# A change to a kernel

A Trainium2 kernel in raw Bass. Each change is traced through the code before it is run; then its result is given, and at the end why.

## The inputs

The reference program's inputs, by name, type and shape:

~~~text
L0_attn_x: float32 [2, 1024, 128]
L0_attn_ln_w: float32 [128]
L0_attn_ln_b: float32 [128]
L0_attn_qkv_w: float32 [384, 128]
L0_attn_qkv_b: float32 [384]
L0_attn_out_w: float32 [128, 128]
L0_attn_out_b: float32 [128]
L0_ffn_w_gate: float32 [352, 128]
L0_ffn_w_up: float32 [352, 128]
L0_ffn_w_down: float32 [128, 352]
L1_attn_gamma: float32 [1, 1, 128]
L1_attn_beta: float32 [1, 1, 128]
L1_attn_w_qkv: float32 [128, 384]
L1_attn_w_out: float32 [128, 128]
L1_attn_b_out: float32 [128]
L1_ffn_router_w: float32 [160, 128]
L1_ffn_expert_bias: float32 [160]
L1_ffn_w_gate: float32 [160, 64, 128]
L1_ffn_w_down: float32 [160, 128, 64]
L1_ffn_w_gate_shared: float32 [64, 128]
L1_ffn_w_down_shared: float32 [128, 64]
~~~

## The kernel

This version passes the check below. Parts that the changes do not touch are left out, as marked.

~~~python
import concourse.bass as bass
from concourse import mybir
from contextlib import ExitStack
F32 = mybir.dt.float32
F32R = mybir.dt.float32r
F16 = mybir.dt.float16
BF16 = mybir.dt.bfloat16
I32 = mybir.dt.int32
ALU = mybir.AluOpType
ACT = mybir.ActivationFunctionType
AX = mybir.AxisListType
P = 128
def two_block_layer_kernel(
    nc, x, ln_w, ln_b, qkv_w, qkv_b, out_w, out_b, w_gate, w_up, w_down,
    gamma, beta, w_qkv1, w_out1, b_out1, router_w, expert_bias, e_gate, e_down,
    sh_gate, sh_down, out,
):
    B, N, D = x.shape
    T = B * N
    NT = T // P
    NB = N // P
    GT = 4
    NG = NT // GT
    CH = 512
    NC = T // CH
    CB = N // CH
    H0, HD0 = 16, 8
    HG = 4
    NHG = H0 // HG
    NBH = B * NHG
    SCALE0 = float(HD0) ** 0.5
    I0 = w_gate.shape[0]
    FP, FA = 88, I0 // 88
    BLK = 16
    GRID_MAX = 6.0
    MAGIC = 1.5 * 2.0 ** 22
    TIE_DOWN = 1.0 - 2.0 ** -22
    H1, HD1 = 4, 32
    SCALE1 = float(HD1) ** -0.5
    NE, INTER, _ = e_gate.shape
    NP = NE // 2
    ROUTED_SCALE = 2.5
    HALF = T // 2
    NE2 = NE - P
    EPS = 1e-5
    assert D == P and T % CH == 0 and P < NE <= 2 * P and 2 * INTER == P and HD1 * H1 == P
    es = ExitStack()
    with es:
        def sb(name, shape, dt, stack=es):
            return stack.enter_context(nc.sbuf_tensor(name, shape, dt))
        def sem(name):
            return es.enter_context(nc.semaphore(name))
        PS = es.enter_context(nc.psum_tensor("PS", [P, 8, 512], F32))
        def bank(k):
            return PS[:, k, :]
        ident = sb("ident", [P, P], F32)
        ident16 = sb("ident16", [P, P], F16)
        identr = sb("identr", [P, P], F32R)
        X = sb("X", [P, NT, D], F32)
        XN = sb("XN", [P, NT, D], F32)
        Hn = sb("Hn", [P, NT, D], F32)
        HT = sb("HT", [P, T], F32)
# ... lines 63 to 84 left out
        shdT = sb("shdT", [P, P], F32)
        ph0 = ExitStack()
        qkvT = sb("qkvT", [P, 3 * D], F32, ph0)
        ss = sb("ss", [P, 2, GT * 32], F32, ph0)
        rt = sb("rt", [P, 2, GT * 32], F32, ph0)
        rn = sb("rn", [P, 2, GT * 32], F32, ph0)
        rw = sb("rw", [P, GT * 32], F32, ph0)
        V = sb("V", [P, NBH, NB, HG * HD0], F32, ph0)
        QT = sb("QT", [P, NHG, N], F16, ph0)
        KT = sb("KT", [P, NHG, N], F16, ph0)
        VS = sb("VS", [P, 2, NB, HG, 32], F32, ph0)
        rden = sb("rden", [P, 2, GT * HG], F32, ph0)
        guT = sb("guT", [P, 2, I0], F32, ph0)
        qy = sb("qy", [P, GT * I0], F32, ph0)
        qe = sb("qe", [P, GT * I0], F32, ph0)
        qs = sb("qs", [P, 128], F32, ph0)
        qi = sb("qi", [P, 128], F32, ph0)
        K4 = sb("K4", [P, 2, GT, H0, 4, HD0], F16, ph0)
        gu_raw = sb("gu_raw", [FP, 2 * FA, D], F32, ph0)
        dn_raw = sb("dn_raw", [P, I0], F32, ph0)
        Gs = sb("Gs", [P, 2, I0], F32, ph0)
        pre = ExitStack()
        qkvw_raw = sb("qkvw_raw", [P, 3, D], F32, pre)
        outw_raw = sb("outw_raw", [P, D], F32, pre)
        QK0 = sb("QK0", [P, 2, GT * 32, HD0], F32, pre)
        pre.close()
        NE_SLOTS = 8
        E = sb("E", [P, NE_SLOTS, 1024], F32, ph0)
        OS = sb("OS", [P, 2, CH], F32, ph0)
        outT = sb("outT", [P, D], F32, ph0)
        AO = sb("AO", [P, B, NB, NHG, HG * HD0], F32, ph0)
        dnT = sb("dnT", [FP, FA, P], F32, ph0)
        pre = ExitStack()
        QK1 = sb("QK1", [P, 2, GT * 32, HD0], F32, pre)
        HL = sb("HL", [P, 2, GT, 2, H0, 2, HD0], F16, pre)
        Q4 = sb("Q4", [P, 2, GT, H0, 4, HD0], F16, pre)
        pre.close()
        HF = sb("HF", [P, NT, I0], F32, ph0)
        hT = sb("hT", [FP, 2, FA, P], F32, ph0)
        aoT = sb("aoT", [P, 2, P], F32, ph0)
        ph0.close()
        QK = [QK0[:, 0], QK0[:, 1], QK1[:, 0], QK1[:, 1]]
        XQ, XQT = Hn, HT
        SQ = [a[:, 0:GT * 32 * HD0].rearrange("p (h d) -> p h d", d=HD0) for a in (qy, qe)]
        ph1 = ExitStack()
        XH = sb("XH", [P, T], F32R, ph1)
        XL = sb("XL", [P, T], F32R, ph1)
        EK = sb("EK", [P, B, N], F32, ph1)
# ... lines 133 to 146 left out
        CWT = sb("CWT", [P, 2, T], F32, ph1)
        CWB = sb("CWB", [P, 2, 2, HALF], F32, ph1)
        SHS = sb("SHS", [P, 2, CH], F32, ph1)
# ... lines 150 to 155 left out
        SI = sb("SI", [P, 2, CH], F32, ph1)
        HM = sb("HM", [P, 4, CH], F32, ph1)
        HH = sb("HH", [P, 4, CH], F32R, ph1)
        HLo = sb("HLo", [P, 4, CH], F32R, ph1)
        MT = sb("MT", [P, T], F32, ph1)
        ph1.close()
        names = (
            "ident_dve bh_act bl_dve ld_x0 ld_x1 ld_x2 ld_x3 ld_attn ld_ffn ld_l1 consts "
            "wT_pe wT_act var_dve sd_act r1_dve xn_pool h_dve hT_pe hT_act qkv_pe qkv_act ss_dve rt_act k4_dve "
            "qkT_pe qkT_act qkT_dve fw_dve fw_pe fw_act xq_dve xqT_pe xqT_dve gu_pe silu_act hf_dve hq_dve "
            "vs_pool qk_pe exp_act av_pe oc_dve oT_pe ao_dve shd_zero "
            "ffT_pe ffT_act ff_pe x1_dve "
            "w2T_pe w2T_act xT_pe xH_act xL_dve h1_pe h1_act rt_pe pr_act cp_dve ct_pe ct_act "
# ... lines 169 to 172 left out
        S = {n: sem(n) for n in names}
        ld_x = [S[f"ld_x{g}"] for g in range(NG)]
        cw_dram = nc.dram_tensor("combine_weights", [NE, T], F32).ap()
# ... lines 176 to 181 left out
        def load_gate(eng, j, q):
            eng.dma_start(wg_raw[:, q, :], one(eg_v, j, "o p h -> (o p) h")).then_inc(S[f"wgl{q}"], 16)
        def load_down(eng, j, q):
            eng.dma_start(wd_raw[:, q, :].rearrange("p (e i) -> p e i", e=2),
                          one(ed_v, j, "o h e i -> (o h) e i")).then_inc(S[f"wdl{q}"], 16)
        def logits(r):
            return bank(4 + r % 2)[:, 0:2 * NE].rearrange("p (t e) -> p t e", t=2)
        def load_combine(eng, j, q, half):
            c = slice(HALF * half, HALF * half + HALF)
            for e in range(2):
                row = cw_dram[bass.ds(j * 2 + e, 1), c]
                eng.dma_start(CWB[INTER * e:INTER * e + INTER, q, half, :], row.broadcast_to([INTER, HALF]))\
                   .then_inc(S[f"cwl{q}{half}"], 16)
        def one(a, j, form):
            return a[bass.ds(j, 1)].rearrange(form)
        AHEAD = 4
        STEPS = 2 * NC
        def by_act(t):
            return min(t, GT) + max(t - GT + 1, 0) // 2
        def by_dve(t):
            return t - by_act(t)
        def by_act_tiles(t0, t1):
            return [t for t in range(t0, t1) if t < GT or t % 2 == 0]
        GRP = NHG * CB
        STEPS0 = GRP * NB
        @block.sync
        def _(sp):
            for g in range(NG):
                sp.dma_start(X[:, GT * g:GT * g + GT, :], x_t[:, GT * g:GT * g + GT, :]).then_inc(ld_x[g], 16)
            sp.dma_start(qkvw_raw[:, :, :], qkv_w.rearrange("(a p) h -> p a h", p=P)).then_inc(S["ld_attn"], 16)
            sp.dma_start(outw_raw[:, :], out_w).then_inc(S["ld_attn"], 16)
            for n, a in enumerate((ln_w, ln_b)):
                sp.dma_start(cols[:, n:n + 1], col(a)).then_inc(S["ld_attn"], 16)
            sp.dma_start(qkvb[:, :], qkv_b.partition_broadcast(P)).then_inc(S["ld_attn"], 16)
            sp.dma_start(outb[:, :], out_b.partition_broadcast(P)).then_inc(S["ld_attn"], 16)
            for n, a in enumerate((w_gate, w_up)):
                sp.dma_start(gu_raw[:, FA * n:FA * n + FA, :], a.rearrange("(a p) h -> p a h", p=FP))\
                  .then_inc(S["ld_ffn"], 16)
            sp.dma_start(dn_raw[:, :], w_down).then_inc(S["ld_ffn"], 16)
            for n, a in enumerate((gamma, beta)):
                sp.dma_start(cols[:, 2 + n:3 + n], a.rearrange("a b d -> d (a b)")).then_inc(S["ld_l1"], 16)
            sp.dma_start(outb1[:, :], b_out1.partition_broadcast(P)).then_inc(S["ld_l1"], 16)
            sp.dma_start(ebias[:, :], expert_bias.partition_broadcast(P)).then_inc(S["ld_l1"], 16)
            sp.dma_start(w1[:, :], w_qkv1).then_inc(S["ld_l1"], 16)
            sp.dma_start(wo1[:, :], w_out1).then_inc(S["ld_l1"], 16)
            sp.dma_start(rt_raw[:, :, :], router_w.rearrange("(a p) h -> p a h", p=80)).then_inc(S["ld_l1"], 16)
            sp.dma_start(shg_raw[:, :], sh_gate).then_inc(S["ld_l1"], 16)
            sp.dma_start(shd_raw[:, :], sh_down).then_inc(S["ld_l1"], 16)
            sp.wait_ge(S["x1_dve"], NT)
            for q in range(2):
                load_gate(sp, q, q)
                load_down(sp, q, q)
            for half in range(2):
                c = slice(HALF * half, HALF * half + HALF)
                sp.wait_ge(S["ct_act"], NT // 4 * (half + 1))
                sp.dma_start(cw_dram[0:P, c], CWT[:, 0, c]).then_inc(S[f"cws{half}"], 16)
                sp.dma_start(cw_dram[P:NE, c], CWT[0:NE2, 1, c]).then_inc(S[f"cws{half}"], 16)
            for half in range(2):
                sp.wait_ge(S[f"cws{half}"], 32)
                for q in range(2):
                    load_combine(sp, q, q, half)
            with sp.Fori(0, NP // 2 - 1) as i:
                for q in range(2):
                    j = i * 2 + (2 + q)
                    sp.wait_ge(S["wg_pe"], i * 2 + (1 + q))
                    load_gate(sp, j, q)
                    sp.wait_ge(S["m_dve"], i * STEPS + (NC * q + NC // 2))
                    load_combine(sp, j, q, 0)
                    sp.wait_ge(S["wg_pe"], i * 2 + (2 + q))
                    load_down(sp, j, q)
                    sp.wait_ge(S["m_dve"], i * STEPS + (NC * q + NC))
                    load_combine(sp, j, q, 1)
            for g in range(NG):
                sp.wait_ge(S["fo_dve"], g + 1)
                sp.dma_start(out_t[:, GT * g:GT * g + GT, :], X[:, GT * g:GT * g + GT, :]).then_inc(S["stored"], 16)
            sp.wait_ge(S["stored"], 16 * NG)
        @block.gpsimd
        def _(pool):
            nc.gpsimd.memset(ident[:, :], 0.0)
            pool.drain()
            nc.gpsimd.affine_select(out=ident[:, :], in_=ident[:, :], compare_op=ALU.not_equal, fill=1.0,
                                    base=0, pattern=[[-1, P]], channel_multiplier=1).then_inc(S["consts"], 1)
            nc.gpsimd.memset(shdT[:, :], 0.0).then_inc(S["shd_zero"], 1)
            nc.gpsimd.memset(VS[:, :, :, :, :], 0.0)
            pool.drain()
            nc.gpsimd.memset(VS[:, :, :, :, HD0:HD0 + 1], 1.0)
            def stage_v(n, s):
                nc.gpsimd.tensor_copy(
                    VS[:, s, :, :, 0:HD0],
                    V[:, n, :, :].rearrange("p k (c d) -> p k c d", c=HG)).then_inc(S["vs_pool"], 1)
            pool.wait_ge(S["qkv_act"], NB)
            pool.drain()
            for s in range(2):
                stage_v(s, s)
            pool.drain()
            for g in range(NG):
                pool.wait_ge(S["r1_dve"], g // CB + 1)
                for t in range(GT * g, GT * g + GT):
                    last = nc.gpsimd.tensor_scalar(XN[:, t, :], X[:, t, :], mv[:, t, 0:1], ir[:, 0, t:t + 1],
                                                   ALU.subtract, ALU.mult)
                last.then_inc(S["xn_pool"], 1)
            pool.wait_ge(S["qkv_act"], NT)
            for n in range(2, NBH):
                pool.wait_ge(S["av_pe"], CB * NB * (n - 1))
                stage_v(n, n % 2)
            pool.wait_ge(S["x1_dve"], NT)
            nc.gpsimd.memset(hmask[:, :], 0.0)
            nc.gpsimd.memset(SHS[:, :, :], 0.0)
            pool.drain()
            for h in range(H1):
                r = slice(HD1 * h, HD1 * h + HD1)
                last = nc.gpsimd.memset(hmask[r, r], 1.0)
            last.then_inc(S["hmask_pool"], 1)
            pool.drain()
            pool.wait_ge(S["ld_l1"], 16 * 9)
            pool.wait_ge(S["h_dve"], 2 * NG)
            nc.gpsimd.tensor_tensor(X[:, :, :], X[:, :, :], XN[:, :, :], ALU.add)
            pool.drain()
            nc.gpsimd.tensor_tensor(X[:, :, :], X[:, :, :], outb1[:, :].unsqueeze(1).broadcast_to([P, NT, D]),
                                    ALU.add).then_inc(S["res_pool"], 1)
        @block.scalar
        def _(act):
            def copy(dst, src):
                return nc.scalar.activation(dst, src, ACT.Copy)
            def roots(n, tiles):
                act.wait_ge(S["var_dve"], n)
                gs = slice(tiles[0], tiles[-1] + 1)
                nc.scalar.activation(sd[:, :, gs], ve[:, :, gs], ACT.Sqrt).then_inc(S["sd_act"], 1)
            def h_T(g):
                act.wait_ge(S["hT_pe"], g + 1)
                nc.scalar.activation(HT[:, CH * g:CH * g + CH], bank(2 + g % 2), ACT.Identity,
                                     bias=cols[:, 1:2], scale=cols[:, 0:1]).then_inc(S["hT_act"], 1)
            def heads(g):
                for j in range(GT):
                    t = GT * g + j
                    act.wait_ge(S["qkv_pe"], t + 1)
                    src = bank(4 + t % 2)
                    qk = src[:, 0:2 * D].rearrange("p (h d) -> p h d", d=HD0)
                    copy(QK[g][:, 32 * j:32 * j + 32, :], qk)
                    nc.scalar.activation(SQ[g % 2][:, 32 * j:32 * j + 32, :], qk, ACT.Square)
                    copy(V[:, NHG * (t // NB):NHG * (t // NB) + NHG, t % NB, :], src[:, 2 * D:3 * D].rearrange("p (n w) -> p n w", n=NHG))\
                        .then_inc(S["qkv_act"], 1)
            roots(1, range(NB))
# ... lines 325 to 335 left out
            heads(1)
            h_T(3)
            def head_roots(g):
                act.wait_ge(S["ss_dve"], g + 1)
                nc.scalar.activation(rt[:, g % 2, :], ss[:, g % 2, :], ACT.Sqrt).then_inc(S["rt_act"], 1)
            def head_T(t):
                k = t % NB
                act.wait_ge(S["qkT_pe"], t + 1)
                src = bank(6 + t % 2).bitcast(F16).rearrange("p (w n t) -> p w n t", w=2, n=NHG)
                copy(KT[:, :, P * k:P * k + P], src[:, 1, :, :])
                copy(QT[:, :, P * k:P * k + P], src[:, 0, :, :]).then_inc(S["qkT_act"], 1)
            def exponentials(b):
                for st in range(STEPS0 * b, STEPS0 * b + STEPS0):
                    for u in range(2):
                        if st >= NE_SLOTS // 2:
                            act.wait_ge(S["av_pe"], st - NE_SLOTS // 2 + 1)
                        act.wait_ge(S["qk_pe"], 2 * st + u + 1)
                        nc.scalar.activation(E[:, (2 * st + u) % NE_SLOTS, :], PS[:, 2 * u:2 * u + 2, :], ACT.Exp,
                                             scale=SCALE0).then_inc(S["exp_act"], 1)
            head_roots(0)
            head_roots(1)
            heads(2)
            heads(3)
            act.wait_ge(S["w2T_pe"], 1)
            copy(rT[:, :], bank(0)[:, 0:NE])
            copy(shgT[:, :], bank(0)[:, NE:NE + INTER])
            act.wait_ge(S["shd_zero"], 1)
            copy(shdT[0:INTER, :], bank(0)[0:INTER, 256:256 + P]).then_inc(S["w2T_act"], 1)
            for t in by_act_tiles(0, NB):
                head_T(t)
            for g in (2, 3):
# ... lines 367 to 382 left out
            def x_T(g):
                act.wait_ge(S["xT_pe"], g + 1)
                copy(XH[:, CH * g:CH * g + CH], bank(2)).then_inc(S["xH_act"], 1)
                act.wait_ge(S["h1_pe"], g + 1)
                nc.scalar.activation(HT[:, CH * g:CH * g + CH], bank(3), ACT.Identity,
                                     bias=cols[:, 3:4], scale=cols[:, 2:3]).then_inc(S["h1_act"], 1)
            def probabilities(r):
                act.wait_ge(S["rt_pe"], r + 1)
                if r >= 2:
                    act.wait_ge(S["cp_dve"], r - 1)
                nc.scalar.activation(pr[:, r % 2, :, :], logits(r), ACT.Sigmoid).then_inc(S["pr_act"], 1)
# ... lines 394 to 398 left out
            for t in range(NT):
# ... lines 400 to 403 left out
                copy(aoT[:, t % 2, :], bank(6 + t % 2)[:, 0:P]).then_inc(S["ffT_act"], 1)
                if t % GT == 1 and t > GT:
                    roots(B + t // GT, range(t // GT * GT - GT, t // GT * GT))
                if t % GT == 0 and t >= 2 * GT:
# ... lines 408 to 410 left out
            def by_expert(r):
                act.wait_ge(S["ct_pe"], r + 1)
                c = slice(2 * P * r, 2 * P * r + 2 * P)
                copy(CWT[:, 0, c], bank(7)[:, 0:2 * P])
                copy(CWT[0:NE2, 1, c], bank(7)[0:NE2, 2 * P:4 * P]).then_inc(S["ct_act"], 1)
            def q1(c, k):
                act.wait_ge(S["q_pe"], c + 1)
                copy(Q1[:, CH * c:CH * c + CH], bank(k)).then_inc(S["q_act"], 1)
            def v1(g, k):
                act.wait_ge(S["v_pe"], g + 1)
                copy(V1[:, GT * g:GT * g + GT, :], bank(k).rearrange("p (t n) -> p t n", t=GT)).then_inc(S["v_act"], 1)
            def exp_k(b):
                act.wait_ge(S["km_dve"], b + 1)
                nc.scalar.activation(EK[:, b, :], PS[:, 0:CB, :], ACT.Exp,
                                     bias=kmax[:, b:b + 1], accum_out=ksum[:, b:b + 1]).then_inc(S["ek_act"], 1)
            def exp_T(g, k):
                act.wait_ge(S["ekT_pe"], g + 1)
                copy(EKt[:, GT * g:GT * g + GT, :], bank(k).rearrange("p (t n) -> p t n", t=GT))\
                    .then_inc(S["ekT_act"], 1)
            def shared(c):
                act.wait_ge(S["sh_pe"], max(2 * c, 1))
                nc.scalar.activation(SHS[0:INTER, c % 2, :], bank(4 + c % 2)[0:INTER, :], ACT.Silu).then_inc(S["sh_act"], 1)
# ... lines 433 to 466 left out
            def w_high(n, what, q, at_bank):
                act.wait_ge(S["wg_pe"], n)
                for dst, at in what:
                    last = copy(dst[:, q[at], :], bank(6 + at_bank)[:, P * at:P * at + P])
                last.then_inc(S["wgh_act"], 1)
            def silu(slot, count):
                act.wait_ge(S["g_pe"], count + 1)
                nc.scalar.activation(SI[:, slot % 2, :], bank(4 + slot % 2), ACT.Silu).then_inc(S["s_act"], 1)
            def high(slot, count):
                act.wait_ge(S["m_dve"], count + 1)
                copy(HH[:, slot % 4, :], HM[:, slot % 4, :]).then_inc(S["hi_act"], 1)
# ... lines 478 to 485 left out
            def expert_steps(i, last):
                for s in range(STEPS):
                    if not (last and s + AHEAD - 1 >= STEPS):
                        silu(s + AHEAD - 1, i * STEPS + (s + AHEAD - 1))
                    if not (last and s + AHEAD - 2 >= STEPS):
                        high(s + AHEAD - 2, i * STEPS + (s + AHEAD - 2))
                    q = s // NC
                    if s % NC == 0 and not (last and q == 1):
                        what = ((wdH, 1),) if last else ((wgH, 0), (wdH, 1))
                        w_high(i * 2 + (3 + q), what, (q, 1 - q), q)
# ... lines 496 to 498 left out
            for c in range(NC):
                act.wait_ge(S["d_pe"], NC * (NP - 1) + c + 1)
                copy(MT[:, CH * c:CH * c + CH], bank(c)).then_inc(S["mt_act"], 1)
        @block.vector
        def _(dve):
            TT, TS, STT = nc.vector.tensor_tensor, nc.vector.tensor_scalar, nc.vector.scalar_tensor_tensor
            def norm_stats(tiles):
                gs = slice(tiles[0], tiles[-1] + 1)
                for t in tiles:
                    if t % GT == 0:
                        dve.wait_ge(ld_x[t // GT], 16)
                    nc.vector.bn_stats(stats[:, t, :], X[:, t, :])
                dve.drain()
                for t in tiles:
                    nc.vector.bn_aggr(mv[:, t, :], stats[:, t, :])
                dve.drain()
                nc.vector.tensor_scalar_add(ve[:, 0, gs], mv[:, gs, 1], EPS)
                TS(ve[:, 1, gs], mv[:, gs, 1], 1.0 + EPS, EPS * EPS, ALU.mult, ALU.add).then_inc(S["var_dve"], 1)
            def inverse_root(dst, root, square, tmp):
                nc.vector.reciprocal(dst, root)
                dve.drain()
                TT(tmp, dst, dst, ALU.mult)
                dve.drain()
                TT(tmp, tmp, square, ALU.mult)
                dve.drain()
                TS(tmp, tmp, -0.5, 1.5, ALU.mult, ALU.add)
                dve.drain()
                TT(dst, dst, tmp, ALU.mult)
                dve.drain()
            def norm_roots(n, tiles):
                gs = slice(tiles[0], tiles[-1] + 1)
                dve.wait_ge(S["sd_act"], n)
                inverse_root(ir[:, :, gs], sd[:, :, gs], ve[:, :, gs], nt[:, :, gs])
            def norm(dst, n, t):
                return TS(dst[:, t, :], X[:, t, :], mv[:, t, 0:1], ir[:, n, t:t + 1], ALU.subtract, ALU.mult)
            def quantise(dst, src, parts, blocks):
                y = qy[0:parts, 0:blocks * BLK].rearrange("p (b k) -> p b k", k=BLK)
                e = qe[0:parts, 0:blocks * BLK].rearrange("p (b k) -> p b k", k=BLK)
# ... lines 537 to 556 left out
                dve.drain()
                return TT(dst, y, s.unsqueeze(2).broadcast_to(wide), ALU.mult)
            dve.wait_ge(S["consts"], 1)
            nc.vector.tensor_copy(ident16[:, :], ident[:, :])
            nc.vector.tensor_copy(identr[:, :], ident[:, :]).then_inc(S["ident_dve"], 1)
            for b in range(B):
                norm_stats(range(NB * b, NB * b + NB))
# ... lines 564 to 573 left out
            def square_sums(g):
                dve.wait_ge(S["qkv_act"], GT * (g + 1))
                nc.vector.tensor_reduce(ss[:, g % 2, :], SQ[g % 2], AX.X, ALU.add)
                dve.drain()
                nc.vector.tensor_scalar_max(ss[:, g % 2, :], ss[:, g % 2, :], 1e-24).then_inc(S["ss_dve"], 1)
            def split_heads(g):
                dve.wait_ge(S["rt_act"], g + 1)
                qk = QK[g][:, :, :]
                inverse_root(rn[:, g % 2, :], rt[:, g % 2, :], ss[:, g % 2, :], rw[:, :])
                TT(qk, qk, rn[:, g % 2, :].unsqueeze(2).broadcast_to([P, GT * 32, HD0]), ALU.mult)
                dve.drain()
                hl = HL[:, g % 2, :, :, :, :, :].rearrange("p t w h s d -> p (t w h) s d")
                nc.vector.tensor_copy(hl[:, :, 0, :], qk)
                dve.drain()
                TT(hl[:, :, 1, :], qk, hl[:, :, 0, :], ALU.subtract)
                dve.drain()
            def head_rows(g):
                for j in range(GT):
                    src = HL[:, g % 2, j, 0, :, :, :].rearrange("p h s d -> p h (s d)")
                    nc.vector.tensor_copy(Q4[:, g % 2, j, :, :, :].rearrange("p h (u s) d -> p h u (s d)", u=2),
                                          src.unsqueeze(2).broadcast_to([P, H0, 2, 2 * HD0]))
                    for part in range(2):
                        src = HL[:, g % 2, j, 1, :, part, :].unsqueeze(2).broadcast_to([P, H0, 2, HD0])
                        last = nc.vector.tensor_copy(K4[:, g % 2, j, :, 2 * part:2 * part + 2, :], src)
                last.then_inc(S["k4_dve"], 1)
            def head_T(t):
                k = t % NB
                dve.wait_ge(S["qkT_pe"], t + 1)
                src = bank(6 + t % 2).bitcast(F16).rearrange("p (w n t) -> p w n t", w=2, n=NHG)
                nc.vector.tensor_copy(KT[:, :, P * k:P * k + P], src[:, 1, :, :])
                nc.vector.tensor_copy(QT[:, :, P * k:P * k + P], src[:, 0, :, :]).then_inc(S["qkT_dve"], 1)
            def divide(m):
                b, n, c = m // GRP, m // CB % NHG, m % CB
                dve.wait_ge(S["oT_pe"], m + 1)
                src = bank(6 + m % 2).rearrange("p (t c w) -> p (t c) w", t=GT, c=HG)
                nc.vector.reciprocal(rden[:, m % 2, :], src[:, :, HD0])
                dve.drain()
                dst = AO[:, b, GT * c:GT * c + GT, n, :].rearrange("p t (c d) -> p t c d", c=HG)
                src = src.rearrange("p (t c) w -> p t c w", c=HG)
                rd = rden[:, m % 2, :].rearrange("p (t c) -> p t c", c=HG)
                TT(dst, src[:, :, :, 0:HD0], rd.unsqueeze(3).broadcast_to([P, GT, HG, HD0]),
                   ALU.mult).then_inc(S["ao_dve"], 1)
            def output(m):
                dve.wait_ge(S["av_pe"], NB * (m + 1))
                if m >= 2:
                    dve.wait_ge(S["oT_pe"], m - 1)
                nc.vector.tensor_copy(OS[:, m % 2, :], bank(4 + m % 2)).then_inc(S["oc_dve"], 1)
                if m % GRP >= 1:
                    divide(m - 1)
                if m % GRP == GRP - 1:
                    divide(m)
            def quantise_weights():
                dve.wait_ge(S["ld_ffn"], 48)
                gu = gu_raw[:, :, :].rearrange("p a (b k) -> p (a b) k", k=BLK)
                quantise(gu, gu, FP, 2 * FA * D // BLK).then_inc(S["fw_dve"], 1)
                dve.drain()
                dn = dn_raw[:, :].rearrange("p (b k) -> p b k", k=BLK)
                quantise(dn, dn, P, I0 // BLK).then_inc(S["fw_dve"], 1)
                dve.drain()
            def quantise_x(g):
                dve.wait_ge(S["hT_pe"], NG)
                dve.wait_ge(S["xn_pool"], g + 1)
                v = [a[:, GT * g:GT * g + GT, :].rearrange("p t (b k) -> p (t b) k", k=BLK) for a in (XQ, XN)]
                quantise(v[0], v[1], P, GT * D // BLK).then_inc(S["xq_dve"], 1)
                dve.drain()
            def quantise_hidden(g):
                dve.drain()
                v = HF[:, GT * g:GT * g + GT, :].rearrange("p t (b k) -> p (t b) k", k=BLK)
                quantise(v, v, P, GT * I0 // BLK).then_inc(S["hq_dve"], 1)
            def residual():
                dve.drain()
                TT(X[:, :, :], X[:, :, :], XN[:, :, :], ALU.add)
                dve.drain()
                TT(X[:, :, :], X[:, :, :], outb[:, :].unsqueeze(1).broadcast_to([P, NT, D]), ALU.add)
            def second_heads(g):
                split_heads(g)
                head_rows(g)
# ... lines 651 to 666 left out
            for g in range(NG):
                quantise_x(g)
                output(3 + g)
            for m in range(3 + NG, GRP):
                output(m)
            def x_T(g):
                dve.wait_ge(S["xqT_pe"], g + 1)
                nc.vector.tensor_copy(XQT[:, CH * g:CH * g + CH], bank(3 + g % 3)).then_inc(S["xqT_dve"], 1)
            for g in range(NG):
                x_T(g)
# ... lines 677 to 691 left out
            def x1(t):
                dve.wait_ge(S["ff_pe"], t + 1)
                TT(X[:, t, :], X[:, t, :], bank(t % 2)[:, 0:D], ALU.add).then_inc(S["x1_dve"], 1)
            def norms(tiles):
                for t in tiles:
                    norm(XN, 0, t)
                    last = norm(Hn, 1, t)
                if t % GT == GT - 1:
                    last.then_inc(S["h_dve"], 1)
            def x_low(g):
                dve.wait_ge(S["xH_act"], g + 1)
                c = slice(CH * g, CH * g + CH)
                TT(XL[:, c], bank(2), XH[:, c].bitcast(F32), ALU.subtract).then_inc(S["xL_dve"], 1)
# ... lines 705 to 741 left out
            def k_max(b):
                dve.wait_ge(S["k_pe"], CB * (b + 1))
                nc.vector.tensor_reduce(kmax[:, b:b + 1], PS[:, 0:CB, :], AX.XY, ALU.max, negate=True)\
                    .then_inc(S["km_dve"], 1)
            def context(b):
                dve.wait_ge(S["cx_pe"], b + 1)
                TT(ctxs[:, b, :], bank(2 + b)[:, 0:P], hmask[:, :], ALU.mult).then_inc(S["cx_dve"], 1)
            def mixed(b):
                dve.wait_ge(S["mix_pe"], b + 1)
                TS(mix[:, b, :], bank((6, 2)[b])[:, 0:P], krec[:, b:b + 1], None, ALU.mult).then_inc(S["mix_dve"], 1)
# ... lines 752 to 771 left out
            def w_low(n, what, q, at_bank):
                dve.wait_ge(S["wgh_act"], n)
                for dst, hi, at in what:
                    last = TT(dst[:, q[at], :], bank(6 + at_bank)[:, P * at:P * at + P], hi[:, q[at], :].bitcast(F32),
                              ALU.subtract)
                last.then_inc(S["wgl_dve"], 1)
            def weigh(slot, count, loaded):
                q, half, c = slot // NC % 2, slot // 2 % 2, slot % 2
                dve.wait_ge(S["s_act"], count + 1)
                if c == 0:
                    dve.wait_ge(S[f"cwl{q}{half}"], loaded)
                TT(HM[:, slot % 4, :], SI[:, slot % 2, :], CWB[:, q, half, CH * c:CH * c + CH], ALU.mult)\
                    .then_inc(S["m_dve"], 1)
            def low(slot, count):
                dve.wait_ge(S["hi_act"], count + 1)
                TT(HLo[:, slot % 4, :], HM[:, slot % 4, :], HH[:, slot % 4, :].bitcast(F32), ALU.subtract)\
                    .then_inc(S["lo_dve"], 1)
# ... lines 789 to 794 left out
            def expert_steps(i, last):
                for s in range(STEPS):
                    if not (last and s + AHEAD - 1 >= STEPS):
                        n = s + AHEAD - 1
                        weigh(n, i * STEPS + n, i * 32 + 32 * (1 + n // STEPS))
                    if not (last and s + AHEAD - 2 >= STEPS):
                        low(s + AHEAD - 2, i * STEPS + (s + AHEAD - 2))
                    q = s // NC
                    if s % NC == 0 and not (last and q == 1):
                        what = ((wdL, wdH, 1),) if last else ((wgL, wgH, 0), (wdL, wdH, 1))
                        w_low(i * 2 + (3 + q), what, (q, 1 - q), q)
            with dve.Fori(0, NP // 2 - 1) as i:
                expert_steps(i, False)
            expert_steps(NP // 2 - 1, True)
            dve.wait_ge(S["res_pool"], 1)
            for g in range(NG):
# ... lines 811 to 814 left out
        def _(pe):
            MM, TR = nc.tensor.matmul, nc.tensor.transpose
            pe.wait_ge(S["consts"], 1)
            pe.wait_ge(S["ld_attn"], 96)
            for a in range(3):
                last = TR(bank(0)[:, P * a:P * a + P], qkvw_raw[:, a, :], ident[:, :])
            last.then_inc(S["wT_pe"], 1)
            TR(bank(1)[:, 0:P], outw_raw[:, :], ident[:, :]).then_inc(S["wT_pe"], 1)
            def h_T(g):
                pe.wait_ge(S["h_dve"], g + 1)
                if g >= 2:
                    pe.wait_ge(S["hT_act"], g - 1)
                for j in range(GT):
                    last = TR(bank(2 + g % 2)[:, P * j:P * j + P], Hn[:, GT * g + j, :], ident[:, :])
                last.then_inc(S["hT_pe"], 1)
            def qkv(g):
                pe.wait_ge(S["hT_act"], g + 1)
                for j in range(GT):
                    t = GT * g + j
                    if t >= 2:
                        pe.wait_ge(S["qkv_act"], t - 1)
                    o = bank(4 + t % 2)[:, 0:3 * D]
                    MM(o, HT[:, P * t:P * t + P], qkvT[:, :], start=True, stop=False)
                    for part in range(2):
                        last = MM(o, identr[:, :], qkvbr[:, part, :], start=False, stop=(part == 1))
                    last.then_inc(S["qkv_pe"], 1)
            def heads_T(t):
                g, j = t // GT, t % GT
                pe.wait_ge(S["k4_dve"], g + 1)
                if t >= 2 and t - 2 in by_act_tiles(0, NT):
                    pe.wait_ge(S["qkT_act"], by_act(t - 1))
                elif t >= 2:
                    pe.wait_ge(S["qkT_dve"], by_dve(t - 1))
                dst = bank(6 + t % 2).bitcast(F16)
                for n in range(NHG):
                    hs = slice(HG * n, HG * n + HG)
                    q = Q4[:, g % 2, j, hs, :, :].rearrange("p c s d -> p (c s d)")
                    k = K4[:, g % 2, j, hs, :, :].rearrange("p c s d -> p (c s d)")
                    TR(dst[:, P * n:P * n + P], q, ident16[:, :])
                    last = TR(dst[:, P * (NHG + n):P * (NHG + n + 1)], k, ident16[:, :])
                last.then_inc(S["qkT_pe"], 1)
            def scores(st, u):
                n, c, k = st // (CB * NB) % NHG, st // NB % CB, st % NB
                if st >= 1:
                    pe.wait_ge(S["exp_act"], 2 * st + u - 1)
                for h in range(2 * u, 2 * u + 2):
                    r = slice(32 * h, 32 * h + 32)
                    last = MM(bank(h), KT[r, n, P * k:P * k + P], QT[r, n, CH * c:CH * c + CH],
                              start=True, stop=True)
                last.then_inc(S["qk_pe"], 1)
            def values(st):
                m, k = st // NB, st % NB
                s = m // CB % 2
                pe.wait_ge(S["exp_act"], 2 * st + 2)
                if st % (CB * NB) == 0:
                    pe.wait_ge(S["vs_pool"], m // CB + 1)
                if k == 0 and m >= 2:
                    pe.wait_ge(S["oc_dve"], m - 1)
                for c in range(HG):
                    e = E[:, (2 * st + c // 2) % NE_SLOTS, CH * (c % 2):CH * (c % 2) + CH]
                    last = MM(PS[32 * c:32 * c + 32, 4 + m % 2, :], VS[:, s, k, c, :], e,
                              start=(k == 0), stop=(k == NB - 1), skip_group_check=True)
                last.then_inc(S["av_pe"], 1)
            def out_T(m):
                pe.wait_ge(S["oc_dve"], m + 1)
                if m >= 2:
                    pe.wait_ge(S["ao_dve"], m - 1)
                for j in range(GT):
                    last = TR(bank(6 + m % 2)[:, P * j:P * j + P], OS[:, m % 2, P * j:P * j + P], ident[:, :])
                last.then_inc(S["oT_pe"], 1)
            LAG = 2
            def attention(b):
                st0, st1 = STEPS0 * b, STEPS0 * b + STEPS0
                for st in range(st0, st1):
                    scores(st, 0)
                    if st >= st0 + LAG:
                        values(st - LAG)
                    scores(st, 1)
                    if st % NB == LAG + 2 and st > st0 + NB:
                        out_T(st // NB - 1)
                for st in range(st1 - LAG, st1):
                    values(st)
                out_T(st1 // NB - 1)
            h_T(0)
            h_T(1)
            pe.wait_ge(S["wT_act"], 2)
            pe.wait_ge(S["ident_dve"], 1)
            pe.wait_ge(S["bl_dve"], 1)
            qkv(0)
            h_T(2)
            qkv(1)
            h_T(3)
            qkv(2)
            qkv(3)
            pe.wait_ge(S["ld_l1"], 16 * 9)
            for a in range(2):
                TR(bank(0)[:, 80 * a:80 * a + 80], rt_raw[:, a, :], ident[0:80, 0:80])
            TR(bank(0)[:, NE:NE + INTER], shg_raw[:, :], ident[0:INTER, 0:INTER])
            TR(bank(0)[0:INTER, 256:256 + P], shd_raw[:, :], ident[:, :]).then_inc(S["w2T_pe"], 1)
            for t in range(NB):
                heads_T(t)
            pe.wait_ge(S["w2T_act"], 1)
            pe.wait_ge(S["qkT_act"], by_act(NB))
            pe.wait_ge(S["qkT_dve"], by_dve(NB))
            pe.wait_ge(S["qkv_act"], NT)
            attention(0)
            pe.wait_ge(S["exp_act"], 2 * STEPS0)
            pe.wait_ge(S["ao_dve"], GRP)
            pe.wait_ge(S["fw_dve"], 1)
            for w in range(2):
                for a in range(FA):
                    last = TR(bank(w)[:, FP * a:FP * a + FP], gu_raw[:, FA * w + a, :], ident[0:FP, 0:FP])
            last.then_inc(S["fw_pe"], 1)
            pe.wait_ge(S["fw_dve"], 2)
            pe.wait_ge(S["hT_act"], NG)
            for a in range(FA):
                last = TR(bank(2)[0:FP, P * a:P * a + P], dn_raw[:, FP * a:FP * a + FP], ident[:, :])
            last.then_inc(S["fw_pe"], 1)
            for g in range(NG):
# ... lines 934 to 936 left out
                for j in range(GT):
                    last = TR(bank(3 + g % 3)[:, P * j:P * j + P], XQ[:, GT * g + j, :], ident[:, :])
                last.then_inc(S["xqT_pe"], 1)
            pe.wait_ge(S["fw_act"], 2)
            for t in range(NT):
                if t <= 1:
                    pe.wait_ge(S["xqT_dve"], 1 if t == 0 else NG)
                if t >= 3:
                    pe.wait_ge(S["hf_dve"], t - 2)
                for w in range(2):
                    last = MM(bank(2 * (t % 3) + w)[:, 0:I0], XQT[:, P * t:P * t + P], guT[:, w, :],
                              start=True, stop=True)
                last.then_inc(S["gu_pe"], 1)
                if t < NB:
# ... lines 951 to 955 left out
            pe.wait_ge(S["hq_dve"], NG)
            pe.wait_ge(S["ao_dve"], 2 * GRP)
            def ff_T(t):
                if t >= 2:
                    pe.wait_ge(S["ffT_act"], t - 1)
                for a in range(FA):
                    TR(bank(4 + t % 2)[0:FP, P * a:P * a + P], HF[:, t, FP * a:FP * a + FP], ident[:, :])
                b, k = t // NB, t % NB
                TR(bank(6 + t % 2)[:, 0:P], AO[:, b, k, :, :].rearrange("p n w -> p (n w)"), ident[:, :])\
                    .then_inc(S["ffT_pe"], 1)
            def ff_mm(t):
                pe.wait_ge(S["ffT_act"], t + 1)
                if t >= 2:
                    pe.wait_ge(S["x1_dve"], t - 1)
                for a in range(FA):
                    MM(bank(t % 2)[:, 0:D], hT[:, t % 2, a, :], dnT[:, a, :], start=(a == 0), stop=False)
                MM(bank(t % 2)[:, 0:D], aoT[:, t % 2, :], outT[:, :], start=False, stop=True)\
                    .then_inc(S["ff_pe"], 1)
# ... lines 974 to 1010 left out
            def combine_T(r):
                pe.wait_ge(S["cp_dve"], r + 1)
                if r >= 1:
                    pe.wait_ge(S["ct_act"], r)
                for t in range(2):
                    w = cw[:, r % 2, t, :]
                    TR(bank(7)[:, P * t:P * t + P], w[:, 0:P], ident[:, :])
                    last = TR(bank(7)[0:NE2, P * (2 + t):P * (3 + t)], w[:, P:NE], ident[:, :])
                last.then_inc(S["ct_pe"], 1)
            def k_T(b):
                for c in range(CB):
                    n = CB * b + c
                    MM(bank(c), w1[:, D:2 * D], HT[:, CH * n:CH * n + CH], start=True, stop=True)\
                        .then_inc(S["k_pe"], 1)
            def q_T(c, k):
                MM(bank(k), w1[:, 0:D], HT[:, CH * c:CH * c + CH], start=True, stop=True).then_inc(S["q_pe"], 1)
            def v_tiles(g, k):
                for j in range(GT):
                    t = GT * g + j
                    last = MM(bank(k)[:, P * j:P * j + P], HT[:, P * t:P * t + P], w1[:, 2 * D:3 * D],
                              start=True, stop=True)
                last.then_inc(S["v_pe"], 1)
            def exp_T(g, k):
                for j in range(GT):
                    n = GT * (g % CB) + j
                    last = TR(bank(k)[:, P * j:P * j + P], EK[:, g // CB, P * n:P * n + P], ident[:, :])
                last.then_inc(S["ekT_pe"], 1)
            def context(b):
                for k in range(NB):
                    t = NB * b + k
                    last = MM(bank(2 + b)[:, 0:P], V1[:, t, :], EKt[:, t, :], start=(k == 0), stop=(k == NB - 1))
                last.then_inc(S["cx_pe"], 1)
            def mix_w(b):
                pe.wait_ge(S["cx_dve"], b + 1)
                MM(bank((6, 2)[b])[:, 0:P], ctxs[:, b, :], wo1[:, :], start=True, stop=True).then_inc(S["mix_pe"], 1)
            def shared_gate(c):
                if c >= 2:
                    pe.wait_ge(S["sh_act"], c - 1)
                o, c = bank(4 + c % 2)[0:INTER, :], slice(CH * c, CH * c + CH)
                MM(o, shgTr[:, 0, :], XH[:, c], start=True, stop=False)
                MM(o, shgTr[:, 0, :], XL[:, c], start=False, stop=False)
                MM(o, shgTr[:, 1, :], XH[:, c], start=False, stop=True).then_inc(S["sh_pe"], 1)
            pe.wait_ge(S["bl_dve"], 2)
            route(0)
# ... lines 1055 to 1102 left out
            for c in range(NC):
                pe.wait_ge(S["mix_dve"], c // CB + 1)
                MM(bank(c), mix[:, c // CB, :], Q1[:, CH * c:CH * c + CH], start=True, stop=False,
                   skip_group_check=True)
            combine_T(6)
            combine_T(7)
            def weights_T(gate_q, down_q, loads, at_bank):
                gate_n, down_n = loads
                last = None
                o = bank(6 + at_bank)
                if gate_q is not None:
                    pe.wait_ge(S[f"wgl{gate_q}"], gate_n)
                    last = TR(o[:, 0:P], wg_raw[:, gate_q, :], ident[:, :])
                if down_q is not None:
                    pe.wait_ge(S[f"wdl{down_q}"], down_n)
                    last = TR(o[:, P:2 * P], wd_raw[:, down_q, :], ident[:, :])
                last.then_inc(S["wg_pe"], 1)
            weights_T(0, 0, (16, 16), 0)
            for c in range(NC):
                pe.wait_ge(S["sh_act"], c + 1)
                MM(bank(c), shdT[:, :], SHS[:, c % 2, :], start=False, stop=False,
                   skip_group_check=True).then_inc(S["sh_pe"], 1)
                if c + 2 < NC:
                    shared_gate(c + 2)
            def gate(slot, count, q):
                if count is not None:
                    pe.wait_ge(S["s_act"], count)
                c = slice(CH * (slot % NC), CH * (slot % NC) + CH)
                o = bank(4 + slot % 2)
                MM(o, wgH[:, q, :], XH[:, c], start=True, stop=False)
                MM(o, wgH[:, q, :], XL[:, c], start=False, stop=False)
                MM(o, wgL[:, q, :], XH[:, c], start=False, stop=True).then_inc(S["g_pe"], 1)
            def down(slot, count, q, stop):
                pe.wait_ge(S["lo_dve"], count + 1)
                o, s = bank(slot % NC), slot % 4
                MM(o, wdH[:, q, :], HH[:, s, :], start=False, stop=False, skip_group_check=True)
                MM(o, wdH[:, q, :], HLo[:, s, :], start=False, stop=False, skip_group_check=True)
                MM(o, wdL[:, q, :], HH[:, s, :], start=False, stop=stop, skip_group_check=True)\
                    .then_inc(S["d_pe"], 1)
# ... lines 1142 to 1147 left out
            def expert_steps(i, last):
                for s in range(STEPS):
                    q, c = s // NC, s % NC
                    if c == 0:
                        pe.wait_ge(S["wgl_dve"], i * 2 + (2 + q))
                    down(s, i * STEPS + s, q, last and q == 1)
                    if c == 0 and not (last and q == 1):
                        weights_T(None if last else q, 1 - q, (i * 16 + 32, i * 16 + 16 * (1 + q)), q)
                    if not (last and s + AHEAD >= STEPS):
                        gate(s + AHEAD, i * STEPS + (s + AHEAD - 1), (s + AHEAD) // NC % 2)
# ... lines 1158 to 1166 left out
_INS = ['L0_attn_x', 'L0_attn_ln_w', 'L0_attn_ln_b', 'L0_attn_qkv_w', 'L0_attn_qkv_b', 'L0_attn_out_w',
# ... lines 1168 to 1170 left out
_OUTS = [((2, 1024, 128), 'float32')]
def kernel(**inputs):
# ... lines 1173 to 1178 left out
    for name in _INS:
        a = _np.ascontiguousarray(inputs[name])
        arrays[f"in_{name}_dram"] = a
        args.append(nc.dram_tensor(f"in_{name}_dram", a.shape, _mybir.dt.from_np(a.dtype), kind="ExternalInput").ap())
    for i, (shape, dtype) in enumerate(_OUTS):
        dt = _mybir.dt.from_np(_np.dtype(dtype))
        args.append(nc.dram_tensor(f"out_{i}_dram", shape, dt, kind="ExternalOutput").ap())
# ... lines 1186 to 1190 left out
~~~

## The check

Each version is built for the chip and then run in the instruction-level simulator with its race detector on. The run must end, and the outputs must be finite and agree with the reference within bounds. A version can fail by a data race, a semaphore race, a deadlock, NaN or inf, wrong values, a read of memory that it has not written, or a refusal by the build. The simulator fills memory that was never written with NaN and refuses most reads of bytes that still belong to an earlier tile.

## Change 1, to the kernel above

~~~diff
--- before.py
+++ after.py
@@ -24,6 +24,7 @@
     CH = 512
     NC = T // CH
     CB = N // CH
+    HQ = CH // 2
     H0, HD0 = 16, 8
     HG = 4
     NHG = H0 // HG
@@ -350,7 +351,7 @@
                         if st >= NE_SLOTS // 2:
                             act.wait_ge(S["av_pe"], st - NE_SLOTS // 2 + 1)
                         act.wait_ge(S["qk_pe"], 2 * st + u + 1)
-                        nc.scalar.activation(E[:, (2 * st + u) % NE_SLOTS, :], PS[:, 2 * u:2 * u + 2, :], ACT.Exp,
+                        nc.scalar.activation(E[:, (2 * st + u) % NE_SLOTS, :], PS[:, 0:HG, HQ * u:HQ * u + HQ], ACT.Exp,
                                              scale=SCALE0).then_inc(S["exp_act"], 1)
             head_roots(0)
             head_roots(1)
@@ -857,10 +858,11 @@
                 n, c, k = st // (CB * NB) % NHG, st // NB % CB, st % NB
                 if st >= 1:
                     pe.wait_ge(S["exp_act"], 2 * st + u - 1)
-                for h in range(2 * u, 2 * u + 2):
+                q0 = CH * c + HQ * u
+                for h in range(HG):
                     r = slice(32 * h, 32 * h + 32)
-                    last = MM(bank(h), KT[r, n, P * k:P * k + P], QT[r, n, CH * c:CH * c + CH],
-                              start=True, stop=True)
+                    last = MM(bank(h)[:, HQ * u:HQ * u + HQ], KT[r, n, P * k:P * k + P], QT[r, n, q0:q0 + HQ],
+                              start=True, stop=True, skip_group_check=True)
                 last.then_inc(S["qk_pe"], 1)
             def values(st):
                 m, k = st // NB, st % NB
@@ -871,7 +873,8 @@
                 if k == 0 and m >= 2:
                     pe.wait_ge(S["oc_dve"], m - 1)
                 for c in range(HG):
-                    e = E[:, (2 * st + c // 2) % NE_SLOTS, CH * (c % 2):CH * (c % 2) + CH]
+                    sl = 2 * st % NE_SLOTS
+                    e = E[:, sl:sl + 2, HQ * c:HQ * c + HQ]
                     last = MM(PS[32 * c:32 * c + 32, 4 + m % 2, :], VS[:, s, k, c, :], e,
                               start=(k == 0), stop=(k == NB - 1), skip_group_check=True)
                 last.then_inc(S["av_pe"], 1)
~~~

### Trace

1. The diff, hunk by hunk.
- Hunk 1 adds `HQ = CH // 2` = 256.
- Hunk 2 (ScalarE, `exponentials`): the Exp source changes from `PS[:, 2 * u:2 * u + 2, :]` to `PS[:, 0:HG, HQ * u:HQ * u + HQ]`. It touches banks 0 to 3, `E`, `qk_pe`, `av_pe`, `exp_act`.
- Hunk 3 (TensorE, `scores`): each `u` now runs four heads on 256 queries, into `bank(h)[:, HQ * u:HQ * u + HQ]`, with `q0 = CH * c + HQ * u` and `skip_group_check=True`. It touches banks 0 to 3, `KT`, `QT`, `exp_act`, `qk_pe`.
- Hunk 4 (TensorE, `values`): the moving operand becomes `E[:, sl:sl + 2, HQ * c:HQ * c + HQ]` with `sl = 2 * st % NE_SLOTS`.

2. Constants. B = 2, N = 1024, CH = 512, CB = 2, NB = 8, HG = 4, NHG = 4, GRP = 8, STEPS0 = 64, NE_SLOTS = 8. No wait or increment is added or removed. No tensor changes size.

3. Are the shapes and bounds legal? The score matmul has `KT[r, n, P * k:P * k + P]` of 32 × 128, `QT[r, n, q0:q0 + HQ]` of 32 × 256, and an output of 128 × 256 fp32 inside one bank. `q0` takes 0, 256 (c = 0) and 512, 768 (c = 1); the largest end is 1024 = N. The Exp reads 4 × 256 = 1024 elements per partition and writes a slot of 1024. In `values`, `2 * st % NE_SLOTS` parses as (2·st) % 8 and gives 0, 2, 4, 6, so `sl + 2` is at most 8; columns end at 256·3 + 256 = 1024. The moving operand is 128 × 2 × 256 = 512 columns against an output of 32 × 512. Its middle dim steps 1024 elements within the partition, which is a step inside a row of `E`. All bounds hold.

4. Is the arithmetic kept? Slot `(2 * st + u) % 8` holds head h at columns 256·h to 256·h + 255 for queries `q0` to `q0 + 255`. `values(st)` for head c reads slot `sl` (u = 0, queries 0 to 255 of the chunk) and then slot `sl + 1` (u = 1, queries 256 to 511), both at columns 256·c. For st = 0, c = 2 that is slots 0 and 1, columns 512 to 767; for st = 63 it is slots 6 and 7. The 512 output columns are in query order, as before. The layout is consistent.

5. Is every byte of `E` written before it is read? `values(st)` has `pe.wait_ge(S["exp_act"], 2 * st + 2)`, which covers Exp (st, 0) and Exp (st, 1), the writers of both slots. The overwrite is guarded by `act.wait_ge(S["av_pe"], st - NE_SLOTS // 2 + 1)`: st = 4 rewrites slots 0 and 1 after `av_pe` ≥ 1, the completion of `values(0)`. That line closes the reuse.

6. Do the written-bits matter? Each score matmul has `start=True, stop=True`. The Trainium skill, "PSUM — Partial Sum Buffer", states that a first matmul clears the bits of the whole bank but leaves the data. Nothing accumulates in banks 0 to 3 during attention, so the other half keeps its scores, and the values survive.

7. Are four consecutive row-tile matmuls a hazard among themselves? Head h uses rows 32·h and writes `bank(h)`, so the four matmuls of one call go to four different banks. The same head always uses the same row tile for its bank. This suspicion closes on `bank(h)`.

8. Can ScalarE read a bank while TensorE writes it? Before the change, u = 0 owned banks 0 and 1 and u = 1 owned banks 2 and 3. The wait `pe.wait_ge(S["exp_act"], 2 * st + u - 1)` is met once Exp (st − 1, u) has finished, the last reader of those same two banks. After the change both values of u write and read all four banks, on all 128 partitions, and the wait is unchanged.

First trip, st = 0. `scores(0, 0)` writes columns 0 to 255 of banks 0 to 3 and raises `qk_pe` to 1. `act.wait_ge(S["qk_pe"], 1)` passes, and Exp (0, 0) reads columns 0 to 255 of banks 0 to 3. In `attention`, `st >= st0 + LAG` is false, so `scores(0, 1)` follows directly. `if st >= 1:` is false, so it waits on nothing, and it writes columns 256 to 511 of banks 0 to 3. No semaphore orders these four matmuls against Exp (0, 0), in either direction.

Second trip, st = 1. `scores(1, 0)` waits for `exp_act` ≥ 1, which is Exp (0, 0) only, and writes columns 0 to 255. Exp (0, 1) was released by `qk_pe` ≥ 2 and reads columns 256 to 511 of the same banks right after Exp (0, 0). Both start off the same event.

Middle trip, st = 30. `scores(30, 1)` waits for `exp_act` ≥ 60, which is Exp (29, 1). Exp (30, 0) is number 61 and is next on ScalarE. `values(28)` in between waits for 58 only. The overlap remains.

Last trip of the first batch, st = 63. `scores(63, 1)` waits for 126, while Exp (63, 0) is number 127. The second batch repeats the pattern up to st = 127.

9. Do disjoint columns make this safe? The bytes differ: the address-level reuse is still ordered, since Exp (st − 1, u) finishes before `scores(st, u)` rewrites its half. The same skill page states that two engines on one bank and quadrant collide even at disjoint columns, that colliding readers mostly get wrong data, and that PSUM is to be guarded by bank and quadrant, not by address. Here TensorE writes and ScalarE reads banks 0 to 3 in all four quadrants with nothing between them. This is an unordered bank conflict, first at `scores(0, 1)` against Exp (0, 0).

10. Remaining places. The counts are unchanged: one `qk_pe` increment per `scores` call, one `exp_act` per Exp, one `av_pe` per `values`, so the waits are met as before and no cycle arises. `values` still writes banks 4 and 5, and `out_T` banks 6 and 7. The entry to `attention(0)` keeps `pe.wait_ge(S["w2T_act"], 1)`, which clears the earlier reads of bank 0 that now precede both halves. The lines that call `exponentials` and `attention(1)` are left out.

11. Weighing. Shapes, layout, `E` reuse and semaphore counts all close. The one fault is in steps 8 and 9: the missing order between the matmuls of one half and the Exp of the other half holds on every schedule and on nearly every trip, beginning at st = 0. It is met before any output is compared, so it ranks above the wrong values it could cause. A pass would need the conflict to be judged by bytes alone. The forecast is a data race in the form of a PSUM bank conflict on banks 0 to 3.

Verdict before the run: it fails with a data race (chance of passing: 7 in 100).

### Result

The version failed with a data race.

~~~text
PsumBankConflict: PSUM bank conflict (core 0): Activation READ(PS) and the earlier PE WRITE(PS) both use PSUM bank 0, partitions 0-31, and nothing orders them: the earlier instruction is PE instruction #141 and engine Activation is only synchronized with PE instructions through #140.
Prior Instruction I-2736 :  PE Matmult out=[dt.float32@PS_set+256:[[4096, 128], [1, 256]]] in=[dt.float16@QT_set+256:[[4096, 32], [1, 256]], dt.float16@KT_set:[[4096, 32], [1, 128]]] start_tensor_calc=True stop_tensor_calc=True tile_size=(32, 128) tile_position=(0, 0) 
Current Instruction I-376 : ACT Activation wait:S[qk_pe]>=1 out=[dt.float32@E_set:[[8192, 128], [1, 1024]]] in=[dt.float32@PS_set:[[4096, 128], [512, 4], [1, 256]], 0, 2.8284271247461903, 0] func=ActivationFunctionType.Exp  update:S[exp_act]++1
~~~

## Trying a fix

Step 8 found it: the earlier PE instruction #141, writing `PS_set+256`, is the first matmul of `scores(0, 1)`; the current Activation, `wait:S[qk_pe]>=1`, is Exp (0, 0). Now that both halves share banks 0 to 3, each `scores` call must await the immediately preceding Exp.

~~~diff
--- before.py
+++ after.py
@@ -857,6 +857,6 @@
             def scores(st, u):
                 n, c, k = st // (CB * NB) % NHG, st // NB % CB, st % NB
-                if st >= 1:
-                    pe.wait_ge(S["exp_act"], 2 * st + u - 1)
+                if 2 * st + u >= 1:
+                    pe.wait_ge(S["exp_act"], 2 * st + u)
                 q0 = CH * c + HQ * u
                 for h in range(HG):
~~~

Call `scores(st, u)` now starts after all earlier Exps, and its own Exp waits for `qk_pe`, so writes and reads of banks 0 to 3 alternate. No cycle arises: the awaited Exp needs only issued scores and `values(st - 4)` at the latest. The four row tiles stay in separate banks. The remaining risks are the left-out entry to `attention(1)` and the untested two-slot operand in `values`; both look small. Chance of passing: 90 in 100.

The patched version passed the check.

The pass bears out step 8 and clears the `attention(1)` entry and the two-slot operand in `values`, which the forecast held open; the patched version was not run on a chip. The patch cures the fault: with both halves on banks 0 to 3, `2 * st + u` is the order needed. It gives up the overlap between one half's scores and the other half's Exp, and keeps the split by queries. Nothing else needs mending.

## Why change 1 failed

The deciding rule comes from the message and from the Trainium skill, "PSUM — Partial Sum Buffer": two engines must be ordered per bank and quadrant, even at disjoint columns. That page reports `PSUM_COLLISION` and mostly wrong reads for such overlaps, so a chip can be harmed too whenever the two accesses overlap in time (not run). The unchanged wait sufficed before because each u owned its own two banks.

The trace in hindsight. The forecast was right. Steps 8 and 9 decided it, the first with the unordered pair and the second with the bank rule, and both hold. The result settles the doubt in step 11: the checker judges by bank, not by bytes. It also shows that the build accepted the new operands of step 3. The layout of step 4 was first compared with the reference in the patched version, which agrees with it. The later overlaps of step 8 (st = 1, 30, 63) were not reached in the failing run. Step 10 noted the left-out calls without resting on them.

To carry over. When a change re-divides PSUM between pipelined halves from separate banks to column ranges of shared banks, check for each matmul that a wait orders it against the other engine's reads of the whole bank and quadrant, not just of its own columns.
